# Pacing of the row gathers on the GpSimd queue in the first mixture's expert loop and in the roll layer, with the shared-expert work on VectorE moved ahead of the first combine

A Trainium2 kernel in raw Bass, reviewed for correctness before it was run.

## The reference

~~~python
import numpy as np
import jax
import jax.numpy as jnp
def _softmax(x, axis=-1):
    return jax.nn.softmax(x, axis=axis)
def _gelu(x):
    return jax.nn.gelu(x, approximate=True)
def _silu(x):
    return jax.nn.silu(x)
def _sigmoid(x):
    return jax.nn.sigmoid(x)
def _layernorm(x, axis=-1, eps=1e-05):
    m = jnp.mean(x, axis=axis, keepdims=True)
    v = jnp.var(x, axis=axis, keepdims=True)
    return (x - m) / jnp.sqrt(v + eps)
def _scatter_add(tgt, idx, src, axis=0):
    return tgt.at[idx].add(src)
def _segment_sum(src, seg, n):
    return jax.ops.segment_sum(src, seg, n)
kernel_name = 'mk_early_fusion_d2_tok_img1024_r4_8a9f63'
def setup_inputs(seed: int=0):
    np.random.seed(seed)
    _w = jnp.asarray
    def _rec_inputs():
        import jax
        import jax.numpy as jnp
        _rk = jax.random.key(seed)
        x = -0.00016672 + 0.999947 * jax.random.normal(jax.random.fold_in(_rk, 1), (32, 3, 96, 96), jnp.float32)
        txt = -0.000196989 + 0.577976 * jax.random.normal(jax.random.fold_in(_rk, 2), (32, 32, 256), jnp.float32)
        return (x, txt)
    x, txt = _rec_inputs()
    def _L0_tok_setup():
        import jax, jax.numpy as jnp
        import numpy as np
        PATCH = 16
        D_MODEL = 256
        def patchify(imgs, p):
            n, c, H, W = imgs.shape
            h, w = (H // p, W // p)
            x = imgs.reshape(n, c, h, p, w, p)
            x = jnp.einsum('nchpwq->nhwpqc', x)
            return x.reshape(n, h * w, p * p * c)
        key = jax.random.key(seed)
        k1, k2, k3 = jax.random.split(key, 3)
        val = jax.random.normal(k1, (64, 3, 96, 96), dtype=jnp.float32)
        in_dim = PATCH * PATCH * 3
        bound = 1.0 / np.sqrt(in_dim)
        W = jax.random.uniform(k2, (D_MODEL, in_dim), dtype=jnp.float32, minval=-bound, maxval=bound)
        b = jax.random.uniform(k3, (D_MODEL,), dtype=jnp.float32, minval=-bound, maxval=bound)
        return {'val': val, 'W': W, 'b': b}
    _L0_tok_all = _L0_tok_setup()
    _L0_tok_in = {k: v for k, v in _L0_tok_all.items() if k in ('W', 'b')}
    del _L0_tok_all
    def _L0_attn_setup():
        import jax, jax.numpy as jnp
        import numpy as np
        D_MODEL = 256
        N_HEADS = 16
        WINDOW = 64
        SEQ = 1024
        BATCH = 1
        NEG_INF = -1e+30
        key = jax.random.key(seed)
        ks = jax.random.split(key, 5)
        scale = 0.02
        inp = {'x': jax.random.normal(ks[0], (BATCH, SEQ, D_MODEL), jnp.float32)}
        for i, name in enumerate(['Wq', 'Wk', 'Wv', 'Wo']):
            inp[name] = jax.random.normal(ks[1 + i], (D_MODEL, D_MODEL), jnp.float32) * scale
        for name in ['bq', 'bk', 'bv', 'bo']:
            inp[name] = jnp.zeros((D_MODEL,), jnp.float32)
        return inp
    _L0_attn_all = _L0_attn_setup()
    _L0_attn_in = {k: v for k, v in _L0_attn_all.items() if k in ('Wq', 'bq', 'Wk', 'bk', 'Wv', 'bv', 'Wo', 'bo')}
    del _L0_attn_all
    def _L0_ffn_setup():
        import jax, jax.numpy as jnp
        import numpy as np
        H = 256
        I = 128
        E = 64
        G = 8
        TOPK_GROUP = 4
        K = 8
        I_SH = 256
        SCALE = 2.5
        def _route(x, router_w, e_bias):
            T = x.shape[0]
            scores = jax.nn.sigmoid(x.astype(jnp.float32) @ router_w.T.astype(jnp.float32))
            sfc = jax.lax.stop_gradient(scores) + e_bias[None, :]
            group_scores = jax.lax.top_k(sfc.reshape(T, G, E // G), 2)[0].sum(-1)
            _, gidx = jax.lax.top_k(group_scores, TOPK_GROUP)
            gmask = jax.nn.one_hot(gidx, G, dtype=sfc.dtype).sum(1)
            smask = jnp.repeat(gmask, E // G, axis=1)
            masked = jnp.where(smask > 0, sfc, 0.0)
            _, topk_idx = jax.lax.top_k(masked, K)
            w = jnp.take_along_axis(scores, topk_idx, axis=1)
            w = w / (w.sum(-1, keepdims=True) + 1e-20)
            return (topk_idx, w * SCALE)
        key = jax.random.key(seed)
        ks = jax.random.split(key, 9)
        s = 0.02
        return {'hidden_states': jax.random.normal(ks[0], (2, 256, H), jnp.float32), 'router_w': jax.random.normal(ks[1], (E, H), jnp.float32) * s, 'e_bias': jnp.zeros((E,), jnp.float32), 'Wg': jax.random.normal(ks[2], (E, H, I), jnp.float32) * s, 'Wu': jax.random.normal(ks[3], (E, H, I), jnp.float32) * s, 'Wd': jax.random.normal(ks[4], (E, I, H), jnp.float32) * s, 'SWg': jax.random.normal(ks[5], (H, I_SH), jnp.float32) * s, 'SWu': jax.random.normal(ks[6], (H, I_SH), jnp.float32) * s, 'SWd': jax.random.normal(ks[7], (I_SH, H), jnp.float32) * s}
    _L0_ffn_all = _L0_ffn_setup()
    _L0_ffn_in = {k: v for k, v in _L0_ffn_all.items() if k in ('router_w', 'e_bias', 'Wg', 'Wu', 'Wd', 'SWg', 'SWu', 'SWd')}
    del _L0_ffn_all
    def _L1_attn_setup():
        import jax, jax.numpy as jnp
        import numpy as np
        EMBED_DIM = 256
        NUM_HEADS = 16
        HEAD_DIM = EMBED_DIM // NUM_HEADS
        SCALING = HEAD_DIM ** (-0.5)
        key = jax.random.key(seed)
        k1, k2, k3, k4, k5 = jax.random.split(key, 5)
        B, S, E, H = (2, 512, EMBED_DIM, NUM_HEADS)
        x = jax.random.normal(k1, (B, S, E), dtype=jnp.float32)
        W_A = jax.random.normal(k2, (H, E), dtype=jnp.float32) * E ** (-0.5)
        W_V = jax.random.normal(k3, (E, E), dtype=jnp.float32) * E ** (-0.5)
        W_O = jax.random.normal(k4, (E, E), dtype=jnp.float32) * E ** (-0.5)
        b_O = jax.random.normal(k5, (E,), dtype=jnp.float32) * 0.01
        return {'x': x, 'W_A': W_A, 'W_V': W_V, 'W_O': W_O, 'b_O': b_O}
    _L1_attn_all = _L1_attn_setup()
    _L1_attn_in = {k: v for k, v in _L1_attn_all.items() if k in ('W_A', 'W_V', 'W_O', 'b_O')}
    del _L1_attn_all
    def _L1_ffn_setup():
        import jax, jax.numpy as jnp
        import numpy as np
        B, S, D, F, E = (4, 512, 256, 1024, 8)
        key = jax.random.key(seed)
        ks = jax.random.split(key, 7)
        s1 = 1.0 / np.sqrt(D)
        s2 = 1.0 / np.sqrt(F)
        x = jax.random.normal(ks[0], (B, S, D), dtype=jnp.float32)
        W1 = jax.random.uniform(ks[1], (E, D, F), jnp.float32, -s1, s1)
        b1 = jax.random.uniform(ks[2], (E, F), jnp.float32, -s1, s1)
        W2 = jax.random.uniform(ks[3], (E, F, D), jnp.float32, -s2, s2)
        b2 = jax.random.uniform(ks[4], (E, D), jnp.float32, -s2, s2)
        Wr = jax.random.uniform(ks[5], (D, E), jnp.float32, -s1, s1)
        br = jax.random.uniform(ks[6], (E,), jnp.float32, -s1, s1)
        return {'x': x, 'W1': W1, 'b1': b1, 'W2': W2, 'b2': b2, 'Wr': Wr, 'br': br}
    _L1_ffn_all = _L1_ffn_setup()
    _L1_ffn_in = {k: v for k, v in _L1_ffn_all.items() if k in ('W1', 'b1', 'W2', 'b2', 'Wr', 'br')}
    del _L1_ffn_all
    return {'x': x, 'txt': txt, 'L0_tok_W': _L0_tok_in['W'], 'L0_tok_b': _L0_tok_in['b'], 'L0_attn_Wq': _L0_attn_in['Wq'], 'L0_attn_bq': _L0_attn_in['bq'], 'L0_attn_Wk': _L0_attn_in['Wk'], 'L0_attn_bk': _L0_attn_in['bk'], 'L0_attn_Wv': _L0_attn_in['Wv'], 'L0_attn_bv': _L0_attn_in['bv'], 'L0_attn_Wo': _L0_attn_in['Wo'], 'L0_attn_bo': _L0_attn_in['bo'], 'L0_ffn_router_w': _L0_ffn_in['router_w'], 'L0_ffn_e_bias': _L0_ffn_in['e_bias'], 'L0_ffn_Wg': _L0_ffn_in['Wg'], 'L0_ffn_Wu': _L0_ffn_in['Wu'], 'L0_ffn_Wd': _L0_ffn_in['Wd'], 'L0_ffn_SWg': _L0_ffn_in['SWg'], 'L0_ffn_SWu': _L0_ffn_in['SWu'], 'L0_ffn_SWd': _L0_ffn_in['SWd'], 'L1_attn_W_A': _L1_attn_in['W_A'], 'L1_attn_W_V': _L1_attn_in['W_V'], 'L1_attn_W_O': _L1_attn_in['W_O'], 'L1_attn_b_O': _L1_attn_in['b_O'], 'L1_ffn_W1': _L1_ffn_in['W1'], 'L1_ffn_b1': _L1_ffn_in['b1'], 'L1_ffn_W2': _L1_ffn_in['W2'], 'L1_ffn_b2': _L1_ffn_in['b2'], 'L1_ffn_Wr': _L1_ffn_in['Wr'], 'L1_ffn_br': _L1_ffn_in['br']}
def reference(x, txt, L0_tok_W, L0_tok_b, L0_attn_Wq, L0_attn_bq, L0_attn_Wk, L0_attn_bk, L0_attn_Wv, L0_attn_bv, L0_attn_Wo, L0_attn_bo, L0_ffn_router_w, L0_ffn_e_bias, L0_ffn_Wg, L0_ffn_Wu, L0_ffn_Wd, L0_ffn_SWg, L0_ffn_SWu, L0_ffn_SWd, L1_attn_W_A, L1_attn_W_V, L1_attn_W_O, L1_attn_b_O, L1_ffn_W1, L1_ffn_b1, L1_ffn_W2, L1_ffn_b2, L1_ffn_Wr, L1_ffn_br):
    import jax
    import jax.numpy as jnp
    def _L0_tok_ref(val, W, b):
        import jax, jax.numpy as jnp
        import numpy as np
        PATCH = 16
        D_MODEL = 256
        def patchify(imgs, p):
            n, c, H, W = imgs.shape
            h, w = (H // p, W // p)
            x = imgs.reshape(n, c, h, p, w, p)
            x = jnp.einsum('nchpwq->nhwpqc', x)
            return x.reshape(n, h * w, p * p * c)
        patches = patchify(val, PATCH)
        return jnp.einsum('nld,md->nlm', patches, W) + b
    def _L0_attn_ref(x, Wq, bq, Wk, bk, Wv, bv, Wo, bo):
        import jax, jax.numpy as jnp
        import numpy as np
        D_MODEL = 256
        N_HEADS = 16
        WINDOW = 64
        SEQ = 1024
        BATCH = 1
        NEG_INF = -1e+30
        B, S, D = x.shape
        H = N_HEADS
        hd = D // H
        q = (x @ Wq + bq).reshape(B, S, H, hd).transpose(0, 2, 1, 3)
        k = (x @ Wk + bk).reshape(B, S, H, hd).transpose(0, 2, 1, 3)
        v = (x @ Wv + bv).reshape(B, S, H, hd).transpose(0, 2, 1, 3)
        scale = 1.0 / jnp.sqrt(jnp.asarray(hd, x.dtype))
        scores = jnp.einsum('bhqd,bhkd->bhqk', q, k) * scale
        i = jnp.arange(S)[:, None]
        j = jnp.arange(S)[None, :]
        allowed = (j <= i) & (i - j < WINDOW)
        scores = jnp.where(allowed, scores, NEG_INF)
        attn = jax.nn.softmax(scores, axis=-1)
        out = jnp.einsum('bhqk,bhkd->bhqd', attn, v)
        out = out.transpose(0, 2, 1, 3).reshape(B, S, D)
        return out @ Wo + bo
    def _L0_ffn_ref(hidden_states, router_w, e_bias, Wg, Wu, Wd, SWg, SWu, SWd):
        import jax, jax.numpy as jnp
        import numpy as np
        H = 256
        I = 128
        E = 64
        G = 8
        TOPK_GROUP = 4
        K = 8
        I_SH = 256
        SCALE = 2.5
        def _route(x, router_w, e_bias):
            T = x.shape[0]
            scores = jax.nn.sigmoid(x.astype(jnp.float32) @ router_w.T.astype(jnp.float32))
            sfc = jax.lax.stop_gradient(scores) + e_bias[None, :]
            group_scores = jax.lax.top_k(sfc.reshape(T, G, E // G), 2)[0].sum(-1)
            _, gidx = jax.lax.top_k(group_scores, TOPK_GROUP)
            gmask = jax.nn.one_hot(gidx, G, dtype=sfc.dtype).sum(1)
            smask = jnp.repeat(gmask, E // G, axis=1)
            masked = jnp.where(smask > 0, sfc, 0.0)
            _, topk_idx = jax.lax.top_k(masked, K)
            w = jnp.take_along_axis(scores, topk_idx, axis=1)
            w = w / (w.sum(-1, keepdims=True) + 1e-20)
            return (topk_idx, w * SCALE)
        orig_shape = hidden_states.shape
        x = hidden_states.reshape(-1, orig_shape[-1])
        T = x.shape[0]
        topk_idx, topk_w = _route(x, router_w, e_bias)
        coef = jnp.zeros((T, E), topk_w.dtype).at[jnp.arange(T)[:, None], topk_idx].add(topk_w)
        g = jnp.einsum('th,ehi->tei', x, Wg)
        u = jnp.einsum('th,ehi->tei', x, Wu)
        h = jax.nn.silu(g) * u * coef[:, :, None]
        moe_out = jnp.einsum('tei,eih->th', h, Wd)
        shared = jax.nn.silu(x @ SWg) * (x @ SWu) @ SWd
        return (moe_out + shared).reshape(orig_shape)
    def _L1_attn_ref(x, W_A, W_V, W_O, b_O):
        import jax, jax.numpy as jnp
        import numpy as np
        EMBED_DIM = 256
        NUM_HEADS = 16
        HEAD_DIM = EMBED_DIM // NUM_HEADS
        SCALING = HEAD_DIM ** (-0.5)
        B, S, E = x.shape
        H, D = (NUM_HEADS, HEAD_DIM)
        z = jnp.einsum('bse,he->bsh', x, W_A) * SCALING
        z = jax.nn.softmax(z, axis=1)
        zp = jnp.transpose(z, (0, 2, 1))
        i = jnp.arange(S)[:, None]
        j = jnp.arange(S)[None, :]
        idx = (i - j) % S
        tril = (j <= i).astype(x.dtype)
        roll = zp[:, :, idx] * tril
        v = jnp.einsum('bse,fe->bsf', x, W_V).reshape(B, S, H, D)
        out = jnp.einsum('bhij,bjhd->bihd', roll, v).reshape(B, S, E)
        return jnp.einsum('bse,fe->bsf', out, W_O) + b_O
    def _L1_ffn_ref(x, W1, b1, W2, b2, Wr, br):
        import jax, jax.numpy as jnp
        import numpy as np
        B, S, D, F, E = (4, 512, 256, 1024, 8)
        b, s, d = x.shape
        e = Wr.shape[1]
        logits = x @ Wr + br
        idx = jnp.argmax(logits, axis=-1)
        probs = jax.nn.softmax(logits, axis=-1)
        gates = jnp.take_along_axis(probs, idx[..., None], axis=-1)[..., 0]
        xf = x.reshape(-1, d)
        idxf = idx.reshape(-1)
        gf = gates.reshape(-1)
        out = jnp.zeros_like(xf)
        for ei in range(e):
            h = jax.nn.gelu(xf @ W1[ei] + b1[ei], approximate=False)
            y = h @ W2[ei] + b2[ei]
            mask = (idxf == ei).astype(xf.dtype)
            out = out + y * (gf * mask)[:, None]
        return out.reshape(b, s, d)
    h = _L0_tok_ref(x, L0_tok_W, L0_tok_b)
    h = jnp.concatenate([h, txt], axis=1)
    h = h + _L0_attn_ref(_layernorm(h, axis=-1), L0_attn_Wq, L0_attn_bq, L0_attn_Wk, L0_attn_bk, L0_attn_Wv, L0_attn_bv, L0_attn_Wo, L0_attn_bo)
    h = h + _L0_ffn_ref(_layernorm(h, axis=-1), L0_ffn_router_w, L0_ffn_e_bias, L0_ffn_Wg, L0_ffn_Wu, L0_ffn_Wd, L0_ffn_SWg, L0_ffn_SWu, L0_ffn_SWd)
    h = h + _L1_attn_ref(_layernorm(h, axis=-1), L1_attn_W_A, L1_attn_W_V, L1_attn_W_O, L1_attn_b_O)
    h = h + _L1_ffn_ref(_layernorm(h, axis=-1), L1_ffn_W1, L1_ffn_b1, L1_ffn_W2, L1_ffn_b2, L1_ffn_Wr, L1_ffn_br)
    return h
_drawn_inputs = setup_inputs
def setup_inputs(seed=0):
    import zlib
    import numpy as np
    out = dict(_drawn_inputs(seed))
    spreads = {'L0_attn_bq': (0.0, 0.8),
     'L0_attn_bk': (0.0, 0.8),
     'L0_attn_bv': (0.0, 0.1),
     'L0_attn_bo': (0.0, 0.1),
     'L0_ffn_e_bias': (0.0, 0.391)}
    factors = {'L0_attn_Wq': 8.0,
     'L0_attn_Wk': 8.0,
     'L0_ffn_router_w': 3.403,
     'L0_ffn_Wg': 2.839,
     'L0_ffn_Wu': 2.828,
     'L0_ffn_Wd': 2.782,
     'L1_attn_b_O': 3.092,
     'L1_ffn_b1': 8.0,
     'L1_ffn_b2': 7.421,
     'L1_ffn_br': 2.724}
    for name, (base, spread) in spreads.items():
        noise = np.random.default_rng([zlib.crc32(name.encode()), seed]).standard_normal(out[name].shape)
        drawn = base * np.exp(spread * noise) if base else spread * noise
        out[name] = jnp.asarray(drawn.astype(out[name].dtype))
    for name, factor in factors.items():
        out[name] = (out[name] * factor).astype(out[name].dtype)
    return out
~~~

## The kernel before

This version passed the check below.

Parts that the change does not touch are left out, as marked.

~~~python
import concourse.bass as bass
from concourse import mybir
from contextlib import ExitStack
import numpy as np
P = 128
D = 256
DC = D // P
B = 32
NPATCH = 36
NTXT = 32
S = NPATCH + NTXT
T = B * S
NT = T // P
PIN = 768
PC = PIN // P
H = 16
HD = D // H
HC = H // DC
WINDOW = 64
NEG = -1e30
EPS = 1e-5
E0, K0, I0 = 64, 8, 128
G0, KG = 8, 4
SCALE0 = 2.5
REPLACED = -3e38
# ... lines 26 to 29 left out
NDFT = 2 * S - 1
NF = S
TOK0 = T // 2
EBLK = 8
ABLK = 4
UNITS = ABLK * DC
HOT_BUFS = 3
SHARED_EARLY = 8
HOT_PARTS = [(0, 6), (6, 12), (12, NT)]
GUESSED = (0, E1 // 2)
# ... lines 40 to 44 left out
ALU = mybir.AluOpType
LN_EXP_SET = 6
ACT = mybir.ActivationFunctionType
AX = mybir.AxisListType
def constants():
# ... lines 50 to 57 left out
    parts = {
        "ident": np.eye(P),
        "before": (p < np.arange(P)[None, :]) * 1.0,
        "iota": np.tile(np.arange(SLOTS0)[None, :], (P, 1)),
# ... lines 62 to 65 left out
        "group_before": np.tile((g[None, :] < g[:, None]).reshape(1, -1) * 1.0, (P, 1)),
        "head_of": (p // HD == np.arange(HC)[None, :]) * 1.0,
        "down_from": np.tile(E1 - np.arange(E1)[None, :], (P, 1)),
# ... lines 69 to 83 left out
def early_fusion(nc, a, out, upto=99):
    ctx = ExitStack()
    with ctx:
        k = {}
        def sb(name, shape, dt=fp32, stack=ctx):
            return stack.enter_context(nc.sbuf_tensor(name, shape, dt))
# ... lines 90 to 102 left out
        x_rows_1 = nc.dram_tensor("m1_x_rows", (T, D), fp32).ap()
        h_rows_1 = nc.dram_tensor("m1_h_rows", (T, D + 1), fp32).ap()
# ... lines 105 to 118 left out
def sems(nc, k, prefix, names):
    made = [nc.alloc_semaphore(f"{prefix}_{n}") for n in names.split()]
# ... lines 121 to 128 left out
def embed_and_norm(nc, a, k):
    h, xn, xT, cst = k["h"], k["xn"], k["xT"], k["cst"]
    NB = B // EBLK
    COLS = EBLK * NPATCH
    ENDS = [(i + 1) * EBLK * S // P for i in range(NB)]
    BATCHES = list(zip([0] + ENDS[:-1], ENDS))
    with ExitStack() as st:
# ... lines 136 to 143 left out
        ps = st.enter_context(nc.psum_tensor("emb_ps", [P, 2, 512], fp32))
        pt = st.enter_context(nc.psum_tensor("emb_pt", [P, 3, 512], fp32))
        pn = st.enter_context(nc.psum_tensor("emb_pn", [P, 3, 512], fp32))
# ... lines 147 to 151 left out
        PARTS = 3
        PCS = PC // PARTS
# ... lines 154 to 279 left out
def window_attention(nc, a, k, m, aT, wo):
    h, xT = k["h"], k["xT"]
    ident = k["const"]("ident")
    NBLK = B // ABLK
    CB = ABLK * S
    VW = HD + 1
    with ExitStack() as st:
# ... lines 287 to 300 left out
        pscore = s_attn.enter_context(nc.psum_tensor("wa_scores", [P, 2, 2, 512], fp32))
        pturn = s_attn.enter_context(nc.psum_tensor("wa_turn", [P, 2, 512], fp32))
        pout = s_attn.enter_context(nc.psum_tensor("wa_out", [P, 512], fp32))
        pjob = s_attn.enter_context(nc.psum_tensor("wa_job", [P, 512], fp32))
# ... lines 305 to 330 left out
        PRO = 2
# ... lines 332 to 338 left out
        with nc.Block() as block:
# ... lines 340 to 379 left out
            def _(pe):
# ... lines 381 to 389 left out
                def do_job(blk, n, job):
                    kind, which = job
                    pe.wait_ge(jobs_moved, job_count(blk, n))
                    if kind == "out":
                        unit = blk * UNITS + which - 4
                        pe.wait_ge(normalised, unit + 1)
                        nc.tensor.transpose(pjob[:, 0:S], outs[:, which % 2, :], ident[0:S, 0:S]).then_inc(jobs_done, 1)
                    elif kind == "v":
                        if which == 0:
                            pe.wait_ge(block_copied, blk + 1)
# ... lines 400 to 464 left out
            def _(dve):
# ... lines 466 to 473 left out
                def body(blk, table):
                    start = isinstance(blk, int) and blk == 0
                    for step in range(UNITS):
# ... lines 477 to 484 left out
                        dve.wait_ge(masked, unit + 1)
                        nc.vector.tensor_reduce(peak[:, step % 2, :], probs[:, step % 4, :, :], AX.X, ALU.max)\
                            .then_inc(peaked, 1)
                        dve.wait_ge(peaked, unit + 1)
# ... lines 489 to 497 left out
            def _(act):
                scale = float(HD) ** -0.5
                def move_job(blk, n, job):
                    kind, which = job
                    act.wait_ge(jobs_done, job_count(blk, n + 1))
                    if kind == "out":
                        place_out(blk, which)
                    elif kind == "v":
                        nc.scalar.activation(vals[:, which, :, 0:HD],
                                             pjob[0:S, 0:D].rearrange("s (m v) -> s m v", v=HD),
# ... lines 508 to 558 left out
def places(k, st, name, E, K, n_slots):
    sb = lambda n, s, d=fp32: k["sb"](f"{name}_{n}", s, d, st)
    return dict(
        E=E, K=K, n_slots=n_slots, token="token" if K == K0 else "token_1",
# ... lines 563 to 577 left out
def count_places_1(nc, dve, link, r, prank, ptotal, ranks_ready, totals_ready):
# ... lines 579 to 593 left out
    link(vt(r["rank"][:, :, :], r["rank"][:, :, :], r["chosen"][:, :, :], ALU.mult))
    link(nc.vector.tensor_reduce(r["slot"][:, :, 0], r["rank"][:, :, :], AX.X, ALU.max))
    link(nc.vector.tensor_copy(r["slot_i"][:, :, :], r["slot"][:, :, :]))
    link(nc.vector.tensor_scalar(r["hi_i"][:, :, :], r["slot_i"][:, :, :], 7, None, ALU.arith_shift_right))
# ... lines 598 to 617 left out
def count_places(nc, dve, link, r, pcount, ptotal, ranks_ready, totals_ready):
    E, K = r["E"], r["K"]
# ... lines 620 to 632 left out
    for t in range(NT):
        last = nc.vector.max(r["slot8"][:, t, :], r["rank"][:, t, :])
    link(last)
    link(nc.vector.tensor_scalar(r["slot_i"][:, :, :], r["slot8"][:, :, 0:K], 1.0, None, ALU.subtract))
# ... lines 637 to 641 left out
def tile_experts(nc, k, link, r, counted):
    E = r["E"]
# ... lines 644 to 660 left out
def attention_and_mixture_0(nc, a, k):
    with ExitStack() as st:
        sb = lambda n, s, d=fp32: k["sb"](f"m0_{n}", s, d, st)
        x_rows = nc.dram_tensor("m0_x_rows", (T, D), fp32).ap()
        y_rows = nc.dram_tensor("m0_y_rows", (SLOTS0 * P, D), fp32).ap()
        coef = sb("coef", [P, NT, E0])
        ids = sb("ids", [P, SLOTS0], u32)
        tile_expert_row = sb("tile_expert_row", [1, 2 * P], i32)
        r = places(k, st, "m0", E0, K0, SLOTS0)
        shared_up, shared_down = sb("shared_up", [P, DC, 2 * D]), sb("shared_down", [P, DC, D])
        with ExitStack() as js:
# ... lines 672 to 679 left out
            join_and_route(nc, k, m, r, aT, wo)
        wt = sb("wt", [P, NT, K0])
        expert_tiles_0(nc, a, k, ids, tile_expert_row, x_rows, y_rows, r, coef, wt)
        clear_sems(nc, k)
        roll_layer(nc, a, k, r, wt, y_rows, shared_up, shared_down)
def join_and_route(nc, k, m, r, aT, wo):
# ... lines 686 to 690 left out
    BATCHES = [(0, 2), (2, 6), (6, 10), (10, 14), (14, NT)]
    batch_of = {t: n for n, (lo, hi) in enumerate(BATCHES) for t in range(lo, hi)}
    with ExitStack() as rs:
# ... lines 694 to 706 left out
        best8 = rb("best8", [P, NT, 8])
        r["lo_is"], r["lo_hot"] = rb("lo_is", [P, HOT_BUFS, K0, P], fp16), rb("lo_hot", [P, HOT_BUFS, K0, P], fp16)
        r["hi_hot"] = rb("hi_hot", [P, HOT_BUFS, K0, SLOTS0], fp16)
        gate_act = rb("gate_act", [P, 2, D])
        up_sb = rb("up_sb", [P, 2, D])
        hid = rb("hid", [P, 2, D])
        down_sb = rb("down_sb", [P, 2, D])
        pup = rs.enter_context(nc.psum_tensor("m0_pup", [P, 2, 512], fp32))
        pdown = rs.enter_context(nc.psum_tensor("m0_pdown", [P, 2, 512], fp32))
        pcount = rs.enter_context(nc.psum_tensor("m0_pcount", [P, 3, 512], fp32))
        ptable = rs.enter_context(nc.psum_tensor("m0_ptable", [P, 512], fp32))
# ... lines 718 to 725 left out
        with nc.Block() as block:
# ... lines 727 to 787 left out
            def _(pe):
# ... lines 789 to 810 left out
                BEHIND = 4
# ... lines 812 to 872 left out
            def _(dve):
# ... lines 874 to 910 left out
                b8 = biased[:, :, :].rearrange("p t (g e) -> p (t g) e", g=G0)
                vt(top1[:, :, :], b8[:, :, 0:4], b8[:, :, 4:8], ALU.max)
                link(vt(low1[:, :, :], b8[:, :, 0:4], b8[:, :, 4:8], ALU.min))
                vt(top2[:, :, :], top1[:, :, 0:2], top1[:, :, 2:4], ALU.max)
                vt(mid2[:, :, :], top1[:, :, 0:2], top1[:, :, 2:4], ALU.min)
                link(vt(low2[:, :, :], low1[:, :, 0:2], low1[:, :, 2:4], ALU.max))
                link(vt(low2[:, :, :], low2[:, :, :], mid2[:, :, :], ALU.max))
                vt(top3[:, :], top2[:, :, 0], top2[:, :, 1], ALU.max)
                vt(mid3[:, :], top2[:, :, 0], top2[:, :, 1], ALU.min)
                link(vt(low3[:, :], low2[:, :, 0], low2[:, :, 1], ALU.max))
                link(vt(low3[:, :], low3[:, :], mid3[:, :], ALU.max))
                link(vt(group[:, :, :].rearrange("p t g -> p (t g)"), top3[:, :], low3[:, :], ALU.add))
                g_in = group[:, :, :].unsqueeze(3).broadcast_to([P, NT, G0, G0])
# ... lines 924 to 935 left out
                for t in range(NT):
                    last = nc.vector.max(best8[:, t, :], biased[:, t, :])
                link(last)
                for t in range(NT):
# ... lines 940 to 968 left out
def one_hots_0(nc, dve, r, low_found, low_ready, hot, hot_used):
    def hots(out, n, pair):
        by_pair = r["iota_h"][:, 0:n].rearrange("p (n two) -> p n two", two=2)
        return nc.vector.tensor_tensor(out.rearrange("p k (n two) -> p k n two", two=2),
                                       by_pair.unsqueeze(1).broadcast_to([P, K0, n // 2, 2]),
                                       pair.unsqueeze(2).broadcast_to([P, K0, n // 2, 2]), ALU.is_equal)
    for t in range(NT):
        u = t % HOT_BUFS
# ... lines 977 to 982 left out
def gather_table_0(nc, pe, r, ptable, hot, low_ready, hot_used, tabled, tiles=range(NT)):
    for t in tiles:
        u = t % HOT_BUFS
        pe.wait_ge(hot, t + 1)
        pe.wait_ge(low_ready, t + 1)
        for kk in range(K0):
            mm = nc.tensor.matmul(ptable[:, 0:r["n_slots"]], r["lo_hot"][:, u, kk, :], r["hi_hot"][:, u, kk, :],
                                  start=(t == 0 and kk == 0), stop=(t == NT - 1 and kk == K0 - 1))
        mm.then_inc(tabled if t == NT - 1 else hot_used, 1)
def expert_tiles_0(nc, a, k, ids, tile_expert_row, x_rows, y_rows, r, coef, wt):
    ident = k["const"]("ident")
    R = 8
    ROUNDS = SLOTS0 // R
    UNROLL = 3
    assert (ROUNDS - 1) % UNROLL == 0 and R * UNROLL % 3 == 0
    LEAD = 6
    UP = DC * 2 * I0
    W = UP + D
    with ExitStack() as es:
        sb = lambda n, s, d=fp32: k["sb"](f"x0_{n}", s, d, es)
        w = sb("w", [P, R, W])
        idx = sb("idx", [P, R], u32)
        x = sb("x", [P, R, D])
        xt = sb("xt", [P, R, D])
        gate = sb("gate", [P, R, I0])
        hid = sb("hid", [P, R, I0])
        y = sb("y", [P, R, D])
        same = sb("same", [P, K0, E0])
        wsum = sb("wsum", [P, NT])
        pturn = es.enter_context(nc.psum_tensor("x0_pturn", [P, 3, 512], fp32))
        pup = es.enter_context(nc.psum_tensor("x0_pup", [P, 3, 512], fp32))
        pdown = es.enter_context(nc.psum_tensor("x0_pdown", [P, 2, 512], fp32))
        (indexed, gathers, turned, turn_moved, up_done, gated, hid_ready, down_done, down_moved, late_in, weighed) = sems(
            nc, k, "x0", "indexed gathers turned turn_moved up_done gated hid_ready down_done down_moved late_in weighed")
        w_in = ring_sems(nc, k, "x0_w_in", R)
        x_in = ring_sems(nc, k, "x0_x_in", R)
        y_out = ring_sems(nc, k, "x0_y_out", R)
        with nc.Block() as block:
            def rounds(eng, body):
                body(True, 0, 0)
                with eng.Fori(1, ROUNDS - UNROLL + 1, UNROLL) as n:
                    for u in range(UNROLL):
                        body(False, n + u, 1 + u)
            @block.sync
# ... lines 1027 to 1042 left out
                        sp.wait_ge(down_done, (n - 1) * R + s + 1)
                        sp.dma_start(w[:, s, :], rows_of(e), cond=(e != held[s])).then_inc(w_in[s], 16)
                        held[s] = e
                sp.wait_ge(late_in, 96)
            @block.gpsimd
            def _(pool):
                def take_ids(n, s):
                    nc.gpsimd.tensor_copy(idx[:, s:s + 1], ids[:, bass.ds(s * ROUNDS + n, 1)]).then_inc(indexed, 1)
                def body(first, n, _):
                    for s in range(R):
                        ahead, at = (n, s + 1) if s + 1 < R else (n + 1, 0)
                        if not first or s + 1 == R:
                            pool.wait_ge(x_in[at], ahead * 16)
                        take_ids(ahead, at)
                        if not first or s >= LEAD:
                            pool.wait_ge(turned, n * R + s - LEAD + 1)
                        pool.wait_ge(indexed, n * R + s + 1)
                        pool.sem_inc(gathers, 1)
                        nc.gpsimd.indirect_dma_start(x[:, s, :], None, x_rows,
                                                     bass.IndirectOffsetOnAxis(ap=idx[:, s:s + 1], axis=0))\
                            .then_inc(x_in[s], 16)
                take_ids(0, 0)
                rounds(pool, body)
            @block.tensor
            def _(pe):
                def turn(n, s, bank):
                    pe.wait_ge(x_in[s], (n + 1) * 16)
                    for c in range(DC):
                        mm = nc.tensor.transpose(pturn[:, bank, c * P:(c + 1) * P], x[:, s, c * P:(c + 1) * P], ident)
                    mm.then_inc(turned, 1)
                def up(j, s, rnd, bank):
                    pe.wait_ge(w_in[s], (rnd + 1) * 16)
                    pe.wait_ge(turn_moved, j + 1)
                    for m in range(2):
                        for c in range(DC):
                            mm = nc.tensor.matmul(pup[:, bank, m * P:(m + 1) * P],
                                                  w[:, s, (m * DC + c) * I0:(m * DC + c + 1) * I0],
                                                  xt[:, s, c * P:(c + 1) * P], start=(c == 0), stop=(c == DC - 1))
                    mm.then_inc(up_done, 1)
                def down(j, s, early):
                    pe.wait_ge(hid_ready, j + 1)
                    if not early:
                        pe.wait_ge(down_moved, j - 1)
# ... lines 1086 to 1129 left out
            def _(dve):
# ... lines 1131 to 1139 left out
                def choice_norm(part):
                    if part:
                        dve.wait_ge(weighed, part)
                    if part == 0:
                        ins = nc.vector.tensor_reduce(wsum[:, :], coef[:, :, :], AX.X, ALU.add)
                    elif part == 1:
                        ins = nc.vector.tensor_scalar(wsum[:, :], wsum[:, :], 1e-20, None, ALU.add)
                    elif part == 2:
                        ins = nc.vector.reciprocal(wsum[:, :], wsum[:, :])
                    else:
# ... lines 1150 to 1153 left out
                def choice_part(t, part):
                    dve.wait_ge(weighed, 4 + 3 * t + part)
                    if part == 0:
                        ins = nc.vector.tensor_tensor(same[:, :, :], r["rank"][:, t, :].unsqueeze(1).broadcast_to([P, K0, E0]),
                                                      r["slot8"][:, t, :].unsqueeze(2).broadcast_to([P, K0, E0]),
                                                      ALU.is_equal)
                    elif part == 1:
                        ins = nc.vector.tensor_tensor(same[:, :, :], same[:, :, :],
                                                      coef[:, t, :].unsqueeze(1).broadcast_to([P, K0, E0]), ALU.mult)
                    else:
                        ins = nc.vector.tensor_reduce(wt[:, t, :], same[:, :, :], AX.X, ALU.add)
                    ins.then_inc(weighed, 1)
                def body(first, n, like):
                    for s in range(R):
# ... lines 1168 to 1172 left out
                        if isinstance(n, int) and 1 <= j <= 4:
                            choice_norm(j - 1)
                        elif isinstance(n, int) and 5 <= j < 5 + 3 * NT:
                            choice_part((j - 5) // 3, (j - 5) % 3)
                STRAIGHT = 1 + 2 * UNROLL
# ... lines 1178 to 1188 left out
def roll_layer(nc, a, k, r, wt, y_rows, shared_up, shared_down):
# ... lines 1190 to 1194 left out
    GI = 4
    NG = B // GI
    GC = GI * S
    CP = 2 * S
    YR = 4
    def tiles_in(g):
        if not 0 <= g < NG:
            return []
# ... lines 1203 to 1207 left out
    def pairs_out(g):
        ts = tiles_out(g)
        return [(ts[n] // 2, ts[n:n + 2]) for n in range(0, len(ts), 2)]
    STEPS = NG + 3
    turns, batches = [], []
    for i in range(STEPS):
        for kind, ts in (("in", tiles_in(i - 1)), ("out", tiles_out(i - 3))):
            turns += [(kind, t) for t in ts]
            if ts:
                batches.append((kind, ts[0]))
    turn_at = {key: n for n, key in enumerate(turns)}
    batch_at = {key: n for n, key in enumerate(batches)}
    with ExitStack() as st:
        sb = lambda n, s, d=fp32: k["sb"](f"rl_{n}", s, d, st)
        idx = sb("idx", [P, NT * K0], u32)
        y = sb("y", [P, YR, K0, D])
        eps = sb("eps", [P, 1])
        stats, mv = (sb(n, [P, 2, NT, w]) for n, w in (("stats", 6), ("mv", 2)))
# ... lines 1226 to 1230 left out
        v = sb("v", [S, 2, GI, D])
        term = sb("term", [NF, 2, 4, 2 * D])
        prod = sb("prod", [NF, 2, 2, 2, D])
        aT = xT
        x4 = sb("x4", [P, 3, D])
        pz = st.enter_context(nc.psum_tensor("rl_pz", [P, 512], fp32))
        po = st.enter_context(nc.psum_tensor("rl_po", [P, 512], fp32))
        pt = st.enter_context(nc.psum_tensor("rl_pt", [P, 512], fp32))
        pr = st.enter_context(nc.psum_tensor("rl_pr", [P, 2, D], fp32))
        pv = st.enter_context(nc.psum_tensor("rl_pv", [P, 2, D], fp32))
        pf = st.enter_context(nc.psum_tensor("rl_pf", [P, 3, 512], fp32))
        plog = po[:, GC:GC + NT * E1]
        (indexed, set_up, added, in_measured, out_measured, logged, rooted, scaled, normed, turned, turn_moved, z_done, z_moved,
         z_shifted, exped, z_normed, z_turned, zt_moved, zf_done, zf_moved, v_done, v_moved, forwarded, terms, multiplied,
         inverted, out_moved, projected, proj_added, logits, rows_out, chain, biased) = sems(
            nc, k, "rl", "indexed set_up added in_measured out_measured logged rooted scaled normed turned turn_moved z_done "
            "z_moved z_shifted exped z_normed z_turned zt_moved zf_done zf_moved v_done v_moved forwarded terms multiplied "
            "inverted out_moved projected proj_added logits rows_out chain biased")
        sh_up, sh_gated, sh_hid, sh_down, sh_added = sems(nc, k, "rl", "sh_up sh_gated sh_hid sh_down sh_added")
        SHARED = list(range(SHARED_EARLY, NT))
        LATE = len(SHARED)
        PER = -(-LATE // len(tiles_in(0)))
        sh_gate, sh_hidden = x4[:, 0, :], x4[:, 1:3, :]
        sh_pdown = [pr[:, 0, :], pv[:, 0, :]]
        y_in = ring_sems(nc, k, "rl_y_in", YR)
        weights_in, = sems(nc, k, "rl", "weights_in")
        w1, w2, _, _ = k["late_weights"]
        with nc.Block() as block:
            @block.sync
            def _(sp):
                for g in range(NG):
                    if g == NG - 4:
                        for s, e in enumerate(GUESSED):
                            sp.dma_start(w1[:, s, :, :], a["w1"][e]).then_inc(weights_in, 16)
                            sp.dma_start(w2[:, s, :, :], a["w2"][e]).then_inc(weights_in, 16)
                    for t in tiles_out(g):
                        sp.wait_ge(normed, turn_at["out", t] + 1)
                        sp.dma_start(x_rows[t * P:(t + 1) * P, :], xn[:, t, :]).then_inc(rows_out, 16)
                        sp.dma_start(k["h_rows_1"][t * P:(t + 1) * P, 0:D], h[:, t, :]).then_inc(rows_out, 16)
                sp.wait_ge(rows_out, 2 * NT * 16)
                sp.wait_ge(weights_in, 64)
            @block.gpsimd
            def _(pool):
                nc.gpsimd.tensor_copy(idx[:, :], r["slot"][:, :, :].rearrange("p t k -> p (t k)")).then_inc(indexed, 1)
                nc.gpsimd.memset(eps[:, :], EPS).then_inc(set_up, 1)
                pool.wait_ge(indexed, 1)
                def add_bias(t):
                    pool.wait_ge(normed, turn_at["in", t] + 1)
                    nc.gpsimd.tensor_tensor(h[:, t, :], h[:, t, :], late["b_o"][:, :], ALU.add).then_inc(biased, 1)
                BEHIND = 4
                for t in range(NT):
                    if t >= YR:
                        pool.wait_ge(added, (t - YR + 1) * K0)
                    for kk in range(K0):
                        n = t * K0 + kk
                        nc.gpsimd.indirect_dma_start(y[:, t % YR, kk, :], None, y_rows,
                                                     bass.IndirectOffsetOnAxis(ap=idx[:, n:n + 1], axis=0))\
                            .then_inc(y_in[t % YR], 16)
                    if t >= BEHIND:
                        add_bias(t - BEHIND)
                for t in range(NT - BEHIND, NT):
                    add_bias(t)
            @block.tensor
            def _(pe):
                def turn(kind, t):
                    n = turn_at[kind, t]
                    pe.wait_ge(normed, n + 1)
                    if n:
                        pe.wait_ge(turn_moved, n)
                    for c in range(DC):
                        mm = nc.tensor.transpose(pt[:, c * P:(c + 1) * P], xn[:, t, c * P:(c + 1) * P], ident)
                    mm.then_inc(turned, 1)
                def mix_logits(g):
                    pe.wait_ge(turn_moved, turn_at["in", tiles_in(g)[-1]] + 1)
                    if g:
                        pe.wait_ge(zf_moved, g)
                    for c in range(DC):
                        mm = nc.tensor.matmul(pz[0:H, 0:GC], late["w_a"][:, c, :], xT[:, c, g * GC:(g + 1) * GC],
                                              start=(c == 0), stop=(c == DC - 1))
                    mm.then_inc(z_done, 1)
                def values(g, p):
                    j = g * 2 + p
# ... lines 1313 to 1327 left out
                def turn_mix(g):
                    pe.wait_ge(z_normed, g + 1)
                    for b in range(GI):
                        mm = nc.tensor.transpose(pz[0:S, b * H:(b + 1) * H], z[:, b, :], ident[0:H, 0:H])
                    mm.then_inc(z_turned, 1)
                def forward_mix(g):
                    pe.wait_ge(zt_moved, g + 1)
# ... lines 1335 to 1382 left out
                def shared_first(n):
# ... lines 1384 to 1386 left out
                    for f in range(4):
                        for c in range(DC):
                            mm = nc.tensor.matmul(pf[:, n % 3, f * P:(f + 1) * P], shared_up[:, c, f * P:(f + 1) * P],
                                                  xT[:, c, t * P:(t + 1) * P], start=(c == 0), stop=(c == DC - 1))
                    mm.then_inc(sh_up, 1)
                def shared_second(n):
                    pe.wait_ge(sh_hid, n + 1)
                    if n >= 2:
                        pe.wait_ge(sh_added, n - 1)
                    for c in range(DC):
                        mm = nc.tensor.matmul(sh_pdown[n % 2], sh_hidden[:, n % 2, c * P:(c + 1) * P], shared_down[:, c, :],
                                              start=(c == 0), stop=(c == DC - 1))
                    mm.then_inc(sh_down, 1)
                for n in range(LATE + 2):
                    if n < LATE:
                        shared_first(n)
                    if n >= 2:
                        shared_second(n - 2)
                pe.wait_ge(sh_added, LATE)
                for i in range(STEPS):
                    g1, g2, g3 = i - 1, i - 2, i - 3
                    has1, has2 = 0 <= g1 < NG, 0 <= g2 < NG
                    outs = tiles_out(g3)
                    if has2:
                        forward(g2, 0, 0)
                        forward(g2, 0, 1)
                        forward(g2, 1, 0)
                    for t in tiles_in(g1):
                        turn("in", t)
                        fill(g1, 1)
# ... lines 1417 to 1460 left out
            def _(act):
# ... lines 1462 to 1466 left out
                def move_mix(g):
                    act.wait_ge(z_done, g + 1)
                    if g:
                        act.wait_ge(z_turned, g)
                    nc.scalar.activation(z[:, :, :].rearrange("m b s -> m (b s)"), pz[0:H, 0:GC], ACT.Copy,
                                         scale=float(HD) ** -0.5).then_inc(z_moved, 1)
# ... lines 1473 to 1502 left out
                def move_mix_turned(g):
                    act.wait_ge(z_turned, g + 1)
                    nc.scalar.activation(zt[:, :, :].rearrange("s b m -> s (b m)"), pz[0:S, 0:GI * H], ACT.Copy)\
                        .then_inc(zt_moved, 1)
                def move_mix_forwarded(g):
# ... lines 1508 to 1510 left out
                    nc.scalar.activation(zf[:, g % 2, :, :, :].rearrange("f r b m -> f (r b m)"), pz[0:NF, GI * H:3 * GI * H],
                                         ACT.Copy).then_inc(zf_moved, 1)
                for n in range(LATE):
                    act.wait_ge(sh_up, n + 1)
                    if n:
                        act.wait_ge(sh_hid, n)
# ... lines 1517 to 1521 left out
                for i in range(STEPS):
                    g1, g2, g3 = i - 1, i - 2, i - 3
                    has1, has2 = 0 <= g1 < NG, 0 <= g2 < NG
                    ins, outs = tiles_in(g1), tiles_out(g3)
                    if has2 and not has1:
                        move_out(g2, 0)
# ... lines 1528 to 1557 left out
            def _(dve):
# ... lines 1559 to 1563 left out
                def combine(t):
                    dve.wait_ge(y_in[t % YR], (t // YR + 1) * K0 * 16)
                    for kk in range(K0):
                        if kk:
                            dve.wait_ge(added, t * K0 + kk)
                        nc.vector.scalar_tensor_tensor(h[:, t, :], y[:, t % YR, kk, :], wt[:, t, kk:kk + 1], h[:, t, :],
                                                       ALU.mult, ALU.add).then_inc(added, 1)
                    dve.wait_ge(added, (t + 1) * K0)
                def measure(kind, t):
                    which = int(kind == "out")
# ... lines 1574 to 1582 left out
                def mix_shift(g):
                    dve.wait_ge(z_moved, g + 1)
                    link(nc.vector.tensor_reduce(zpeak[:, :], z[:, :, :], AX.X, ALU.max))
                    nc.vector.tensor_tensor(z[:, :, :], z[:, :, :], zpeak[:, :].unsqueeze(2).broadcast_to([H, GI, S]),
                                            ALU.subtract).then_inc(z_shifted, 1)
# ... lines 1588 to 1593 left out
                def add_projected(m, ts):
                    dve.wait_ge(projected, m + 1)
                    dve.wait_ge(biased, ts[-1] + 1)
                    nc.vector.tensor_tensor(h[:, ts[0]:ts[-1] + 1, :], h[:, ts[0]:ts[-1] + 1, :], pr[:, 0:len(ts), :],
                                            ALU.add).then_inc(proj_added, 1)
                def multiply(g, p):
# ... lines 1600 to 1618 left out
                def shared_hidden(n):
                    dve.wait_ge(sh_gated, n + 1)
                    if n >= 2:
                        dve.wait_ge(sh_down, n - 1)
                    nc.vector.tensor_tensor(sh_hidden[:, n % 2, :], sh_gate, pf[:, n % 3, D:2 * D], ALU.mult).then_inc(sh_hid, 1)
                def shared_add(n):
                    t = SHARED[n]
                    dve.wait_ge(sh_down, n + 1)
                    nc.vector.tensor_tensor(h[:, t, :], h[:, t, :], sh_pdown[n % 2], ALU.add).then_inc(sh_added, 1)
                def shared(first, last):
                    for n in range(first, last):
                        if n < LATE:
                            shared_hidden(n)
                        if 0 <= n - 2 < LATE:
                            shared_add(n - 2)
                for i in range(STEPS):
                    g1, g2, g3 = i - 1, i - 2, i - 3
                    has1, has2 = 0 <= g1 < NG, 0 <= g2 < NG
                    outs, now = tiles_out(g3), tiles_in(i)
                    if has1:
                        scale("in", tiles_in(g1))
                    for m, ts in pairs_out(g3):
                        add_projected(m, ts)
                    if has2 and not has1:
                        multiply(g2, 0)
                        multiply(g2, 1)
                        for t in outs:
                            dve.wait_ge(proj_added, t // 2 + 1)
                            measure("out", t)
                        scale("out", outs)
                        continue
                    for t in outs:
                        dve.wait_ge(proj_added, t // 2 + 1)
                        measure("out", t)
                    if has2:
                        multiply(g2, 0)
                    if outs:
                        scale("out", outs)
                    for t in now[:-1]:
                        if i == 0:
                            shared(t * PER, (t + 1) * PER)
                        combine(t)
                        measure("in", t)
                    if has1:
                        mix_shift(g1)
                    if has2:
                        multiply(g2, 1)
                    if has1:
                        mix_norm(g1)
                    for t in now[-1:]:
                        if i == 0:
                            shared(t * PER, LATE + 2)
                            dve.wait_ge(sh_added, LATE)
                        combine(t)
                        measure("in", t)
                dve.wait_ge(logits, NT)
                link(nc.vector.tensor_tensor(logit1[:, :, :], plog.rearrange("p (t e) -> p t e", e=E1),
                                             late["br"][:, :].unsqueeze(1).broadcast_to([P, NT, E1]), ALU.add))
def mixture_1(nc, a, k):
    h = k["h"]
    with ExitStack() as st:
        sb = lambda n, s, d=fp32: k["sb"](f"m1_{n}", s, d, st)
        x_rows = k["x_rows_1"]
        gate = sb("gate", [P, NT])
        ids, ids_out = sb("ids", [P, SLOTS1], u32), sb("ids_out", [P, SLOTS1], u32)
        tile_expert_row = sb("tile_expert_row", [1, 2 * P], i32)
        r = dict(E=E1, K=1, n_slots=SLOTS1)
        r["chosen"], r["rank"] = sb("chosen", [P, NT, E1]), sb("rank", [P, NT, E1])
        r["chosen_b"] = sb("chosen_b", [P, NT, E1], bf16)
        r["rank_b"], r["ones_b"] = sb("rank_b", [P, P], bf16), sb("ones_b", [P, P], bf16)
        r["iota_h"], r["token_h"] = sb("iota_h", [P, P], fp16), sb("token_h", [P, NT], fp16)
        r["carry"], r["upto"] = sb("carry", [P, E1 * NT]), sb("upto", [P, E1 * NT])
        r["tiles"], r["tiles_i"] = sb("tiles", [P, E1]), sb("tiles_i", [P, E1], i32)
        r["zeros"], r["ends"], r["base"] = (sb(n, [P, E1]) for n in ("zeros", "ends", "base"))
# ... lines 1693 to 1699 left out
        with ExitStack() as rs:
# ... lines 1701 to 1706 left out
            prank = rs.enter_context(nc.psum_tensor("m1_prank", [P, 512], fp32))[:, 0:NT * E1]
            ptotal = rs.enter_context(nc.psum_tensor("m1_ptotal", [P, 512], fp32))[:, 0:NT * E1]
            ptable = rs.enter_context(nc.psum_tensor("m1_ptable", [P, 512], fp32))
            prow = rs.enter_context(nc.psum_tensor("m1_prow", [1, 512], fp32))
# ... lines 1711 to 1713 left out
            with nc.Block() as block:
# ... lines 1715 to 1746 left out
                def _(dve):
# ... lines 1748 to 1753 left out
                    wide = lambda x: x[:, :].unsqueeze(2).broadcast_to([P, NT, E1])
                    link(nc.vector.tensor_reduce(peak[:, :], logit[:, :, :], AX.X, ALU.max))
                    link(vt(order[:, :, :], logit[:, :, :], wide(peak), ALU.is_equal))
                    link(vt(order[:, :, :], order[:, :, :],
                            k["const"]("down_from").unsqueeze(1).broadcast_to([P, NT, E1]), ALU.mult))
                    vt(logit[:, :, :], logit[:, :, :], wide(peak), ALU.subtract).then_inc(shifted, 1)
                    dve.wait_ge(shifted, 1)
                    link(nc.vector.tensor_reduce(peak[:, :], order[:, :, :], AX.X, ALU.max))
                    vt(r["chosen_b"][:, :, :], order[:, :, :], wide(peak), ALU.is_equal).then_inc(chosen_ready, 1)
                    link(vt(r["chosen"][:, :, :], order[:, :, :], wide(peak), ALU.is_equal))
# ... lines 1764 to 1782 left out
def expert_tiles_1(nc, a, k, r, ids, ids_out, tile_expert_row, x_rows, w1, w2, b1, b2):
    ident = k["const"]("ident")
    R = 2
    ROUNDS = SLOTS1 // R
    UNROLL = 5
    assert (ROUNDS - 2) % UNROLL == 0
    HB = 4
    with ExitStack() as es:
# ... lines 1791 to 1796 left out
        pturn = es.enter_context(nc.psum_tensor("x1_pturn", [P, R, 512], fp32))
        pup = es.enter_context(nc.psum_tensor("x1_pup", [P, R, FC1 // HB, 512], fp32))
        pdown = es.enter_context(nc.psum_tensor("x1_pdown", [P, R, 512], fp32))
# ... lines 1800 to 1807 left out
        with nc.Block() as block:
# ... lines 1809 to 1843 left out
            def _(pool):
# ... lines 1845 to 1863 left out
                AHEAD = R + 1
# ... lines 1865 to 1962 left out
_INPUTS = ["patches", "txt", "tok_w", "tok_b", "wq", "wk", "wv", "wo", "bq", "bk", "bv", "bo",
# ... lines 1964 to 1996 left out
def kernel(**inputs):
# ... lines 1998 to 2002 left out
    for name in _INPUTS:
        v = np.ascontiguousarray(laid[name])
        arrays[f"in_{name}"] = v
        handles[name] = nc.dram_tensor(f"in_{name}", v.shape, mybir.dt.from_np(v.dtype), kind="ExternalInput").ap()
    out = nc.dram_tensor("out_h", (T, D), fp32, kind="ExternalOutput").ap()
# ... lines 2008 to 2011 left out
~~~

## The change

The change spreads the indirect gathers out instead of letting them pile up on the DMA engines. In the expert loop, a small `memset` after each gather occupies GpSimd briefly. In the roll layer, gathers are released by semaphores that already track the shared expert (`sh_up`, `sh_down`) and the mixing steps (`z_done`, `z_turned`). VectorE now finishes all late shared-expert tiles before the first `combine`, so that work no longer waits on gathered rows.

~~~diff
--- before.py
+++ after.py
@@ -1001,8 +1001,9 @@
     with ExitStack() as es:
         sb = lambda n, s, d=fp32: k["sb"](f"x0_{n}", s, d, es)
         w = sb("w", [P, R, W])
         idx = sb("idx", [P, R], u32)
+        hold = sb("hold", [P, 64])
         x = sb("x", [P, R, D])
         xt = sb("xt", [P, R, D])
         gate = sb("gate", [P, R, I0])
         hid = sb("hid", [P, R, I0])
@@ -1060,8 +1061,9 @@
                         pool.sem_inc(gathers, 1)
                         nc.gpsimd.indirect_dma_start(x[:, s, :], None, x_rows,
                                                      bass.IndirectOffsetOnAxis(ap=idx[:, s:s + 1], axis=0))\
                             .then_inc(x_in[s], 16)
+                        nc.gpsimd.memset(hold[:, :], 0.0)
                 take_ids(0, 0)
                 rounds(pool, body)
             @block.tensor
             def _(pe):
@@ -1248,9 +1250,8 @@
             "inverted out_moved projected proj_added logits rows_out chain biased")
         sh_up, sh_gated, sh_hid, sh_down, sh_added = sems(nc, k, "rl", "sh_up sh_gated sh_hid sh_down sh_added")
         SHARED = list(range(SHARED_EARLY, NT))
         LATE = len(SHARED)
-        PER = -(-LATE // len(tiles_in(0)))
         sh_gate, sh_hidden = x4[:, 0, :], x4[:, 1:3, :]
         sh_pdown = [pr[:, 0, :], pv[:, 0, :]]
         y_in = ring_sems(nc, k, "rl_y_in", YR)
         weights_in, = sems(nc, k, "rl", "weights_in")
@@ -1277,13 +1278,27 @@
                 def add_bias(t):
                     pool.wait_ge(normed, turn_at["in", t] + 1)
                     nc.gpsimd.tensor_tensor(h[:, t, :], h[:, t, :], late["b_o"][:, :], ALU.add).then_inc(biased, 1)
                 BEHIND = 4
+                paced = []
+                for n in range(LATE + 2):
+                    if n < LATE:
+                        paced.append((sh_up, n + 1))
+                    if n >= 2:
+                        paced.append((sh_down, n - 1))
                 for t in range(NT):
                     if t >= YR:
                         pool.wait_ge(added, (t - YR + 1) * K0)
                     for kk in range(K0):
                         n = t * K0 + kk
+                        if 1 <= n <= len(paced):
+                            pool.wait_ge(*paced[n - 1])
+                        if t >= YR and kk == K0 // 2:
+                            g = max(0, (t - YR - 1) // 2)
+                            if t - YR == tiles_in(g)[-1]:
+                                pool.wait_ge(z_done, g + 1)
+                            elif g:
+                                pool.wait_ge(z_turned, g)
                         nc.gpsimd.indirect_dma_start(y[:, t % YR, kk, :], None, y_rows,
                                                      bass.IndirectOffsetOnAxis(ap=idx[:, n:n + 1], axis=0))\
                             .then_inc(y_in[t % YR], 16)
                     if t >= BEHIND:
@@ -1653,11 +1668,12 @@
                     if has2:
                         multiply(g2, 0)
                     if outs:
                         scale("out", outs)
+                    if i == 0:
+                        shared(0, LATE + 2)
+                        dve.wait_ge(sh_added, LATE)
                     for t in now[:-1]:
-                        if i == 0:
-                            shared(t * PER, (t + 1) * PER)
                         combine(t)
                         measure("in", t)
                     if has1:
                         mix_shift(g1)
@@ -1665,11 +1681,8 @@
                         multiply(g2, 1)
                     if has1:
                         mix_norm(g1)
                     for t in now[-1:]:
-                        if i == 0:
-                            shared(t * PER, LATE + 2)
-                            dve.wait_ge(sh_added, LATE)
                         combine(t)
                         measure("in", t)
                 dve.wait_ge(logits, NT)
                 link(nc.vector.tensor_tensor(logit1[:, :, :], plog.rearrange("p (t e) -> p t e", e=E1),
~~~

## The check

The check is the build for the chip, then a run in the instruction-level simulator with its race detector on. The run must end, and the outputs must be finite and agree with the reference within bounds. The ways it can end:

A. it passes
B. a data race: two accesses to the same memory (SBUF, PSUM or DRAM) that nothing orders, a PSUM bank conflict among them
C. a semaphore race: a wait that different increments can meet, or an increment or clear that is not ordered with a wait and can change what the wait sees
D. deadlock or hang: instructions wait on each other for ever, whether the build finds the cycle, the simulator stops, or the run times out
E. NaN or inf turns up in an output or on the way
F. wrong values: finite, but they differ from the reference by more than the check allows
G. a read of memory that was never written or still holds another tile's data, or an access out of bounds
H. the build refuses the kernel: no space, an operand or instruction that the hardware rules do not allow, or a check of the builder such as low-precision accumulation
I. the chip stops the program with an error

## The review, before the run

**Least trusted place: `nc.gpsimd.memset(hold[:, :], 0.0)`.** The same 256 bytes per partition are written on every step with no `then_inc`.
- Number the steps j. Step j issues `take_ids(j+1)`, waits for `indexed >= j+1`, starts the gather, then runs the memset.
- The copy that satisfies that wait was issued in step j-1, before memset j-1. The wait therefore proves that memset j-2 finished and says nothing about memset j-1.
- Adjacent memsets are ordered only by being on one engine.
- Nothing reads `hold`, both writes store zero, and each GpSimd core rewrites only its own 16 partitions. The Trainium skill (GPSIMD Engine Reference) describes stale data when a *different* core's partitions are read, which does not happen here.
- A detector that accepts only semaphore edges could still report write-after-write. The surrounding code is careful about same-engine hazards: `dve.wait_ge(shifted, 1)` precedes an overwrite of `peak`. This remains the main doubt.

**End of the expert block.** The last memset is not awaited before its bytes are reused by `rl_*` tensors. The final `take_ids(ahead, at)` was already in that position, since its increment goes one past the last wait, and that version passed. The block exit covers both.

**Space.** `hold` adds 256 B. The visible expert buffers total about 58 KB: `w` 24 KB; `x`, `xt` and `y` 8 KB each; `gate` and `hid` 4 KB each; `same` 2 KB. The roll layer opens on the same base with `y` at 32 KB, `term` at 16 KB, and `v` and `prod` at 8 KB each. It is larger than the expert block, so this fits.

**Shared-expert pacing.** `LATE` = 17 - 8 = 9, so `paced` has 9 + 9 = 18 entries.
- They gate gathers n = 1..18, which lie in tiles 0 to 2, before any `added` wait.
- The highest values awaited are `sh_up` 9 and `sh_down` 9, exactly what TensorE produces.
- At i = 0 VectorE has no scale, projection or multiply work, so it goes straight to `shared(0, LATE + 2)`. The visible part of that chain involves TensorE, ScalarE and VectorE only, with no gather in it, so no cycle forms.
- n = 0..10 still covers `shared_hidden` 0..8 and `shared_add` 0..8, as the split calls did with `PER` = 3.
- `shared_add` touches tiles 8 to 16. The wait `sh_added >= LATE` now precedes every combine, which is stronger than before.

**Mixing pacing.** A group has 272 tokens, which implies `tiles_in(0)` = [0,1,2] and `tiles_in(g)` = [2g+1, 2g+2]. Let u = t - 4, running 0..12. The formula maps u to its own group.
- Last tile, u = 2g+2: the wait is `z_done >= g+1`, and the gather held is the second half of tile 2g+6, in group g+2. `mix_logits(g)` runs in TensorE step g+1. VectorE combines tile 2g+6 only at the end of step g+2, so it can supply all of step g+1 from tiles already gathered.
- First tile, u = 2g+1: the wait is `z_turned >= g`. `mix_norm(g-1)` runs in VectorE step g, after combining 2g+1 and before 2g+2. The held gather belongs to tile 2g+5, which is later.
- The last waits are `z_turned >= 5` (u = 11) and `z_done >= 6` (u = 12), out of 8 increments each.

**Bias coupling.** While held at t = 2g+6, GpSimd has issued biases through tile 2g+1. `add_projected` in step g+1 needs tile 2g-3, and in step g+2 tile 2g-1. At t = 2g+5 the margin is similar. No deadlock.

**Buffer reuse.** `y[:, t % YR]` is still guarded by `added >= (t-YR+1)*K0`, and each combine waits for the full 128 counts per use of `y_in`. PSUM ownership (`pf`, `pr`, `pv`) and `x4` are unchanged, including TensorE's wait on `sh_added`.

**Semaphores.** The new waits are monotone, each on a single TensorE producer, with no clear inside the block.

**Numerics.** The sums into each tile of `h` keep their order, since shared adds still precede the combines for tiles 8 to 16.

The counts close. Only the unsynchronised memset is left open; its same-engine, same-partition, never-read character makes a pass somewhat more likely.

Chances: A 58%, B 32%, C 1%, D 4%, E 1%, F 1%, G 1%, H 2%, I 0%.

Forecast: A.

## The result

The version failed with a data race.

~~~text
RaceCondition: Single-core race (core 0)
WRITE(x0_hold) without proper synchronization with prior op WRITE(x0_hold) which is Pool instruction #124, but this WRITE is only synchronized with Pool instructions through #122.
Prior Instruction I-7664 :  PL Memset out=[dt.float32@x0_hold_set:[[64, 128], [1, 64]]] mode=Const constant=0 
Current Instruction I-7671 :  PL Memset out=[dt.float32@x0_hold_set:[[64, 128], [1, 64]]] mode=Const constant=0 
~~~

## The repair

A later version passed the same check. Against the failing version:

~~~diff
--- before.py
+++ after.py
@@ -996,19 +996,18 @@
     UNROLL = 3
     assert (ROUNDS - 1) % UNROLL == 0 and R * UNROLL % 3 == 0
     LEAD = 6
     UP = DC * 2 * I0
     W = UP + D
     with ExitStack() as es:
         sb = lambda n, s, d=fp32: k["sb"](f"x0_{n}", s, d, es)
         w = sb("w", [P, R, W])
         idx = sb("idx", [P, R], u32)
-        hold = sb("hold", [P, 64])
         x = sb("x", [P, R, D])
         xt = sb("xt", [P, R, D])
         gate = sb("gate", [P, R, I0])
         hid = sb("hid", [P, R, I0])
         y = sb("y", [P, R, D])
         same = sb("same", [P, K0, E0])
         wsum = sb("wsum", [P, NT])
         pturn = es.enter_context(nc.psum_tensor("x0_pturn", [P, 3, 512], fp32))
         pup = es.enter_context(nc.psum_tensor("x0_pup", [P, 3, 512], fp32))
@@ -1050,25 +1049,24 @@
                 def take_ids(n, s):
                     nc.gpsimd.tensor_copy(idx[:, s:s + 1], ids[:, bass.ds(s * ROUNDS + n, 1)]).then_inc(indexed, 1)
                 def body(first, n, _):
                     for s in range(R):
                         ahead, at = (n, s + 1) if s + 1 < R else (n + 1, 0)
                         if not first or s + 1 == R:
                             pool.wait_ge(x_in[at], ahead * 16)
                         take_ids(ahead, at)
                         if not first or s >= LEAD:
-                            pool.wait_ge(turned, n * R + s - LEAD + 1)
+                            pool.wait_ge(turn_moved, n * R + s - LEAD + 1)
                         pool.wait_ge(indexed, n * R + s + 1)
                         pool.sem_inc(gathers, 1)
                         nc.gpsimd.indirect_dma_start(x[:, s, :], None, x_rows,
                                                      bass.IndirectOffsetOnAxis(ap=idx[:, s:s + 1], axis=0))\
                             .then_inc(x_in[s], 16)
-                        nc.gpsimd.memset(hold[:, :], 0.0)
                 take_ids(0, 0)
                 rounds(pool, body)
             @block.tensor
             def _(pe):
                 def turn(n, s, bank):
                     pe.wait_ge(x_in[s], (n + 1) * 16)
                     for c in range(DC):
                         mm = nc.tensor.transpose(pturn[:, bank, c * P:(c + 1) * P], x[:, s, c * P:(c + 1) * P], ident)
                     mm.then_inc(turned, 1)
~~~

## Which parts matter

Each of these was run through the same check:

- only the part of the repair at lines 1059 to 1059 (from `pool.wait_ge(turned, n * R + s - LEAD + 1)`) of the failing version: failed with a data race, as before
- only the part of the repair at lines 1065 to 1065 (from `nc.gpsimd.memset(hold[:, :], 0.0)`) of the failing version: passed the check

## Why

**The fault.** The added line `nc.gpsimd.memset(hold[:, :], 0.0)` writes the same 64 columns of `x0_hold` on every step. It has no `then_inc`, so nothing can wait for it directly. It also has no alternating buffer, so each memset overwrites what the previous one wrote.

Number the steps j = n * R + s. Each step on the Pool queue runs in this order:

1. the wait on `x_in`, where present, then `take_ids(ahead, at)`, the copy for step j+1, which increments `indexed`;
2. the wait on `turned`, where present, then `pool.wait_ge(indexed, n * R + s + 1)`;
3. `pool.sem_inc(gathers, 1)`;
4. the indirect gather;
5. the memset.

The copy for step 0 is issued before the loop. `indexed >= j+1` is therefore met by the copy for step j, which was issued at the start of step j-1. Memset j-1 comes at the end of step j-1, after that copy. When memset j is issued, the newest Pool work known to be complete is the copy at the start of step j-1. That covers memset j-2 but not memset j-1.

The other waits in the step do not close the gap. The `x_in` waits cover gather completions. `turned >= j-5` covers a transpose of a row tile gathered six steps back. None of them follows memset j-1.

**The message.** It names two memsets on `x0_hold_set`. The prior one is Pool instruction #124, and the current one is synchronized only through #122. This fits #122 being the copy at the start of the prior memset's step, if exactly one of the instructions between that copy and the memset (the waits, the `sem_inc` and the gather) is counted. The output does not show which one is counted, nor which loop trip these instructions belong to.

**The repair.** The part runs decide it. Removing the memset alone passed the check. Changing `turned` to `turn_moved` alone failed with a data race, as before.

Deleting the memset removes the second write, so no pair of accesses to `hold` is left to order. This is a real removal, not a silencing. Nothing reads `hold`, so no value is lost. What goes with it is the short occupation of GpSimd after each gather.

The `turn_moved` line has nothing to do with the fault. It makes the gather wait for a different event. The older wait already protected `x[:, s, :]`: with R = 8, gather j reuses the slot of step j-8, and `turned >= j-5` covers the transpose of step j-6.

Removing the `hold` declaration is cleanup. The run that removed only the memset kept the declaration and passed.

The rest of the change is untouched by the repair: the `paced` list, the `z_done` and `z_turned` waits, and the earlier `shared(0, LATE + 2)`. All of it is in the version that passed.

**Not settled.** Keeping the memset, giving it its own semaphore and waiting on that before the next one should also order the pair (not run). Whether the last memset would also have conflicted with later users of those bytes is not shown, because the report names this one pair.

## On a chip

Probably no harm: both writes store zero to the same bytes, nothing reads `hold`, and the GPSIMD page of the Trainium skill says each core serves its own 16 partitions and starts an instruction after finishing its share of the one before. This rests on that page and the code; nothing was run on a chip, and reuse of the bytes after the block was not examined by any run.

## The review in hindsight

The review named the cause exactly and then chose another letter. It picked the memset as its least trusted place and counted that the `indexed` wait "proves that memset j-2 finished and says nothing about memset j-1". That is the gap the tool reported.

The step that went wrong is the last one: "its same-engine, same-partition, never-read character makes a pass somewhat more likely". It let harmlessness on the hardware stand in for ordering, although category B asks only whether something orders two accesses to the same memory. Identical values and the lack of a reader do not supply an order.

The code held the evidence. `pool.wait_ge(indexed, n * R + s + 1)` makes GpSimd wait on its own copy before it uses `idx`. In `combine`, `dve.wait_ge(added, t * K0 + kk)` stands between successive VectorE writes to `h[:, t, :]`. The review itself cited `dve.wait_ge(shifted, 1)`. Dependent operations on one engine are given semaphores in these places, and the new memset was given none.

Its closing of the roll-layer pacing held up: those lines are in the version that passed.

## What to carry to other kernels

When an instruction is added off TensorE only for its delay, treat its output as a real buffer: every repeat into the same bytes is a write after a write, so look for the wait or explicit drain that orders it, even on one engine and even if nothing reads the result. Work out which instruction satisfies the nearest wait, whether its increment is on a compute instruction or a drain, and whether the earlier write comes before or after it in the queue; here the copy ran ahead of the memset, so the wait covered one memset too few. When a trace finds an unordered pair, harmless values are no reason to expect the race detector to accept it.
